# A change to a kernel

A Trainium2 kernel in raw Bass. Each change is traced through the code before it is run; then its result is given, and at the end why.

## The inputs

From the reference program:

~~~python
kernel_name = 'mk_gnn_resnorm_d2_gnn_r8_3acd85'
~~~

The reference program's inputs, by name, type and shape:

~~~text
x: float32 [12500, 32]
src: int32 [400000]
dst: int32 [400000]
edge_attr_32: float32 [400000, 32]
L0_gnn_W1: float32 [32, 32]
L0_gnn_att_s1: float32 [2, 16]
L0_gnn_att_d1: float32 [2, 16]
L0_gnn_b1: float32 [32]
L0_gnn_ea1: float32 [1]
L0_gnn_W2: float32 [32, 32]
L0_gnn_att_s2: float32 [2, 16]
L0_gnn_att_d2: float32 [2, 16]
L0_gnn_b2: float32 [32]
L0_gnn_W3: float32 [32, 32]
L0_gnn_att_s3: float32 [1, 32]
L0_gnn_att_d3: float32 [1, 32]
L0_gnn_b3: float32 [32]
L1_gnn_W1: float32 [96, 64]
L1_gnn_b1: float32 [64]
L1_gnn_W2: float32 [64, 32]
L1_gnn_b2: float32 [32]
~~~

## The kernel

This version passes the check below. Parts that the changes do not touch are left out, as marked.

~~~python
import concourse.bass as bass
from concourse import mybir
from contextlib import ExitStack
N_NODES, N_EDGES, F = 12500, 400000, 32
HID = 64
P = 128
NT = 98
NP = P * NT
NQ = 4
L = 512
SQ = 32
W = L // SQ
NB = 4
NI = 196 // NB
NC = 196
# ... lines 16 to 18 left out
TAILS = (352, 320)
NF = NC - len(TAILS)
FULL = NF * NQ * L
assert EP == N_EDGES and NF * L + sum(TAILS) == Q and all(0 < c <= L and c % SQ == 0 for c in TAILS)
ROW = F + 2
OW = F + 4
BIG = float(2 ** 126)
TU = 7
NU = NT // TU
TN = 14
NN = NT // TN
LEAD = L
SAMPLES = NT * 8
BLK = 7
NBLK = NT // BLK
KT = -(-(P * NBLK + SAMPLES) // P)
SLOTS = 14
assert LEAD == L
# ... lines 37 to 42 stand in the diff
def need(eng, sem, value):
    if isinstance(value, int) and value <= 0:
        return
    eng.wait_ge(sem, value)
def build(nc, I, out):
    fp32, bf16, i32 = mybir.dt.float32, mybir.dt.bfloat16, mybir.dt.int32
    ALU, ACT, AX = mybir.AluOpType, mybir.ActivationFunctionType, mybir.AxisListType
    ctx = ExitStack()
    with ctx:
        ctx.enter_context(nc.allow_non_contiguous_dma(reason="small parameter and index loads"))
        def dram(name, shape, dt):
            return nc.dram_tensor(name, shape, dt, kind="Internal").ap()
        def sb(name, shape, dt=fp32):
            return ctx.enter_context(nc.sbuf_tensor(name, shape, dt))
        def sem(name):
            return ctx.enter_context(nc.semaphore(name))
        def view(t, offset, dims, parts=P, p0=0):
            row = 1
            for n in t.shape[1:]:
                row *= n
            return bass.AP(tensor=t, offset=offset + p0 * row, ap=[[row, parts]] + dims)
        dstp = I["dst"]
        rrow = dram("rrow", (NC * NQ * L, 1), bf16)
        table = dram("table", (NP, F), fp32)
        adtable = dram("adtable", (NP, 2), fp32)
        aux = dram("aux", (EL, 2), fp32)
        tablex = dram("tablex", (NP, HID), fp32)
        adx = dram("adx", (NP, HID), fp32)
        auxx = dram("auxx", (EL, HID), fp32)
# ... lines 72 to 78 left out
        idx_all = sb("idx_all", [P, NC + NB, W], i32)
# ... lines 80 to 105 left out
        w_x = sb("w_x", [P, 4, 2, HID])
# ... lines 107 to 112 left out
        riota = view(nodebuf, 12 * L, [[1, SAMPLES]])
        first_pair = view(x1_nm, 0, [[1, SAMPLES]])
        kid = sb("kid", [P, KT])
        kid_last = sb("kid_last", [P, KT])
        row_cnt = sb("row_cnt", [P, KT])
        blk_odd = sb("blk_odd", [P, NBLK])
        j_half = sb("j_half", [P, BLK])
        miota = sb("miota", [P, P])
        rows_below = sb("rows_below", [P, NBLK])
        pair_row = sb("pair_row", [P, KT])
        pair_blk = sb("pair_blk", [P, KT])
        pair_p = sb("pair_p", [P, KT])
        pair_i = sb("pair_i", [P, KT])
        rowidx = sb("rowidx", [P, KT], i32)
        bound = sb("bound", [P, KT, BLK])
        below = sb("below", [P, KT, BLK])
        is_i = sb("is_i", [P, KT, NBLK])
        nid_half = sb("nid_half", [P, NT])
# ... lines 131 to 136 stand in the diff
        r_sb = [sb(f"r_sb{b}", [P, L]) for b in range(2)]
        adf = [sb(f"adf{b}", [P, L]) for b in range(2)]
        u_sb = sb("u_sb", [P, L])
        pc = sb("pc", [P, L])
        mb = [sb(f"mb{b}", [P, L + 1]) for b in range(2)]
        s_b = [sb(f"s_b{b}", [P, L]) for b in range(2)]
        d_b = [sb(f"d_b{b}", [P, L]) for b in range(2)]
        dm_t = sb("dm_t", [P, 2, W, SQ])
        o_sb = [sb(f"o_sb{b}", [P, W, OW]) for b in range(2)]
        gx = g
        xd_in = [sb(f"xd_in{b}", [P, W, HID]) for b in range(2)]
        xds = [[adf[b], h_sb[b]] for b in range(2)]
        pre = [pc, mb[0]]
        xe_t = [sb(f"xe_t{b}", [P, L]) for b in range(2)]
        hid = d_b
        ends = sb("ends", [P, 3, OW])
        m4 = sb("m4", [P, 4, TN, 2])
        nm = sb("nm", [P, TN, 2])
# ... lines 155 to 165 left out
        Z0 = THX0 + 2 * TN * HID
        Z1, Z2 = Z0 + TN * F, Z0 + 2 * TN * F
        assert Z2 + TN * F <= 2 * TU * L
        ng = view(nodebuf, 0, [[OW, NT], [1, OW]])
        thx = [view(nodebuf, THX0 + b * TN * HID, [[HID, TN], [1, HID]]) for b in range(2)]
        z, z2, e_sb = (view(nodebuf, at, [[F, TN], [1, F]]) for at in (Z0, Z1, Z2))
        xn = [view(xe_t[b], 0, [[F, TN], [1, F]]) for b in range(2)]
        xt = view(u_sb, 0, [[P, 4], [1, P]])
        spare = s_b + d_b + adf + [u_sb]
        row_ids = [rowbuf[:, t, :] if t < SLOTS else spare[t - SLOTS][:, :].bitcast(i32) for t in range(KT)]
        x_t = [view(g[u // 2], u % 2 * 4 * P, [[P, 4], [1, P]]) for u in range(NN)]
        sel_p = [view((xd_in + [dm_t])[t // 8], t % 8 * P, [[1, P]]) for t in range(KT)]
        sel_v = [(pc, h_sb[0], h_sb[1], r_sb[0], r_sb[1])[t // 5] for t in range(KT)]
        tdx = g + xd_in + [view(dm_t, 0, [[HID, W], [1, HID]])]
        bank = [ctx.enter_context(nc.psum_tensor(f"bank{k}", [P, 512], fp32)) for k in range(6)]
        xw = ctx.enter_context(nc.psum_tensor("xw", [P, 2, 512], fp32))
        p_r, p_ad, p_as = bank[0:2], bank[2], bank[3]
        p_hid, p_v = (bank[4], bank[5]), bank[3]
        p_xd, p_xs = xw[:, 0, :], (bank[2][:, :], xw[:, 1, :])
        p_t, p_n = bank[0], bank[1:5]
        p_start, p_next = bank[5][:, 0:NT], bank[5][0:P - 1, P:P + 2]
# ... lines 187 to 193 stand in the diff
            "d", "ph", "s", "ts", "td", "tm", "dm", "st0", "st1")}
        e_g = [[sem(f"e_g{k}{h}") for h in range(2)] for k in range(NB)]
        M = {n: sem("m_" + n) for n in (
            "ld0", "ld1", "pr", "rs", "txd", "xds", "pre", "txs", "z", "phid", "rel", "pv", "scan", "out", "st0", "st1")}
# ... lines 198 to 203 stand in the diff
            eng.sem_inc(S[which], 1)
        block = ctx.enter_context(nc.Block())
        def chunk_rows(rows, v):
            if type(v) is int and v >= NF:
                return rows[NQ * first(v):NQ * first(v + 1), :].rearrange("(p j) w -> p (j w)", p=P)
            t = rows[0:FULL, :].rearrange("(v p j) w -> v p (j w)", p=P, j=W)
            return t[v, :, :] if isinstance(v, int) else t[bass.ds(v, 1), :, :].rearrange("v p k -> (v p) k")
        def cols(v, k=None):
            v = v if k is None else v * NB + k
            return TAILS[v - NF] if type(v) is int and v >= NF else L
        def before(v, k=None):
            v = v if k is None else v * NB + k
            return cols(v - 1) if type(v) is int and v > NF else L
        def chunk_tile(t, v, w):
            row = 1
            for n in t.shape[1:]:
                row *= n
            return bass.AP(tensor=t, offset=0, ap=[[row, P], [1, cols(v) // SQ * w]])
        def quarters(rows, v):
            if type(v) is int and v >= NF:
                return rows[NQ * first(v):NQ * first(v + 1), :].rearrange("(q l) w -> q (l w)", q=NQ)
            t = rows[0:FULL, :].rearrange("(v q l) w -> v q (l w)", q=NQ, l=L)
            return t[v, :, :] if isinstance(v, int) else t[bass.ds(v, 1), :, :].rearrange("v q k -> (v q) k")
# ... lines 227 to 230 left out
        def _(eng):
# ... lines 232 to 251 left out
            for v in range(NF, NC):
# ... lines 253 to 262 left out
            def later_inputs():
                for k in range(8):
                    at = (k // 2) * Q + (k % 2) * HALF * L
                    eng.dma_start(dt_[:, k, :], bass.AP(tensor=dstp.tensor, offset=LEAD + at - 1, ap=[[L, HALF], [1, L + 1]]))\
# ... lines 267 to 271 left out
                    par(bias[l][:, :], I[f"L0_gnn_b{l + 1}"].partition_broadcast(P))
                    att_s = I[f"L0_gnn_att_s{l + 1}"]
                    for q in range(NQ):
                        par(att_col[l][q * F:(q + 1) * F, :], att_s.rearrange("a (c b) -> (a c) b", b=1))
                    if l:
                        att_d_rows(l, par)
                par(bias2[:, :], I["L1_gnn_b2"].partition_broadcast(P))
                par(ea_s[:, 0:1], I["L0_gnn_ea1"].partition_broadcast(P))
                for q in range(NQ):
                    at = slice(q * F, (q + 1) * F)
                    par(b_hid[at, :], I["L1_gnn_b1"].rearrange("(h k) -> k h", h=2))
                    par(w_hid[at, :, at], I["L1_gnn_W1"][2 * F:3 * F, :].rearrange("f (h k) -> f h k", h=2))
                    par(w_out[at, :, at], I["L1_gnn_W2"].rearrange("(h k) o -> k h o", h=2))
                    par(w_x[at, q, :, :], I["L1_gnn_W1"][0:2 * F, :].rearrange("(k f) o -> f k o", k=2))
                assert n_par[0] == N_PAR, n_par
                eng.dma_start(x_nm[:, :, :].rearrange("p t f -> p (t f)"), I["x"].rearrange("(p t) f -> p (t f)", t=NT)).then_inc(S["xload"], 16)
            def quarters_r(v):
                t = rrow.rearrange("(v q l) w -> v q (l w)", q=NQ, l=L)
# ... lines 290 to 301 stand in the diff
                n0 = step * NN
                if step:
                    if step < 4:
                        src = bass.AP(tensor=state.tensor, offset=(NQ * first(NC - 1) + TAILS[-1] - 1) * OW, ap=[[0, P], [TAILS[-1] * OW, 3], [1, OW]])
                        for b in range(2):
                            eng.wait_ge(E[f"st{b}"], done_st(step - 1))
                        eng.dma_start(ends[:, :, :], src).then_inc(D["ends"], 16)
                    else:
                        src = bass.AP(tensor=vmax.tensor, offset=(NQ * first(NC - 1) + TAILS[-1] - 1) * F, ap=[[0, P], [TAILS[-1] * F, 3], [1, F]])
                        for b in range(2):
                            eng.wait_ge(M[f"st{b}"], done_st(0))
                        eng.dma_start(ends[:, :, 0:F], src).then_inc(D["ends"], 16)
                if step == 4:
                    return
                w, w_d, h_tab, d_tab, h_src = (F, 2, table, adtable, th) if step < 3 else (HID, HID, tablex, adx, thx)
                for u in range(NN):
                    need(eng, D["tb"], n0 + u + 1)
                    tick(eng, "tickl")
                    d_src = td[:, u * TN:(u + 1) * TN, :] if step < 3 else tdx[u][:, 0:TN, :]
                    for t, k, src in ((d_tab, w_d, d_src), (h_tab, w, h_src[u % 2][:, :, :])):
                        tv = t.rearrange("(p t) c -> p (t c)", t=NT)
                        eng.dma_start(tv[:, u * k * TN:(u + 1) * k * TN], src.rearrange("p t c -> p (t c)")).then_inc(D[f"tst{u % 2}"], 16)
                if step == 0:
                    fill_aux()
                    later_inputs()
                    eng.wait_ge(S["rw"], 1)
                    for k in range(8):
                        at = (k % 2) * HALF * NQ * L + (k // 2) * L
                        n = min(HALF, NF - (k % 2) * HALF)
                        eng.dma_start(bass.AP(tensor=rrow.tensor, offset=at, ap=[[NQ * L, n], [1, L]]), rbf[0:n, k, :]).then_inc(S["rw"], 16)
                    for v, at, f, l, n in pieces:
                        eng.dma_start(bass.AP(tensor=rrow.tensor, offset=v * NQ * L + at, ap=[[NQ * L, 1], [L, NQ], [1, n]]),
                                      view(rbf, L + l, [[2 * L, NQ], [1, n]], parts=1, p0=f - HALF)).then_inc(S["rw"], 16)
                for u in range(NN):
                    eng.wait_ge(n_s[u], (step + 1) * TN * 16)
                for b in range(2):
                    eng.wait_ge(D[f"tst{b}"], TST[b][step + 1])
                t, o = (adtable, aux) if step < 3 else (adx, auxx)
                for q in range(NQ):
                    eng.dma_start(o[q * L:q * L + 1, :], t[bass.ds(head[q], 1), :]).then_inc(D["headw"], 16)
                eng.wait_ge(D["headw"], 16 * NQ * (step + 1))
            for layer in range(3):
# ... lines 344 to 369 stand in the diff
                tick(eng, "tickl")
                load_r(v, b, M[f"ld{b}"])
                eng.dma_start(chunk_tile(xd_in[b], v, HID), chunk_rows(auxx, v)).then_inc(M[f"ld{b}"], 16)
                e_ = I["edge_attr_32"]
                eng.dma_start(xe_t[b][:, :], e_[v, :, :] if isinstance(v, int) else e_[bass.ds(v, 1), :, :].rearrange("v p l -> (v p) l"))\
# ... lines 375 to 387 stand in the diff
                eng.wait_ge(D["xn"], 3 * NN + u + 1)
                a, c = u * TU, (u + 1) * TU
                rows_out = out[0:(P - 1) * NT, :].rearrange("(p t) f -> p (t f)", t=NT)
                for p0, p1 in ((0, 112), (112, P - 1)):
                    eng.dma_start(rows_out[p0:p1, a * F:c * F], x1_nm[p0:p1, a:c, :].rearrange("p t f -> p (t f)")).then_inc(D["out"], 16)
                    n_out += 16
                c = min(c, LAST_P)
                if a < c:
                    eng.dma_start(out[(P - 1) * NT + a:(P - 1) * NT + c, :].rearrange("(p t) f -> p (t f)", p=1),
                                  x1_nm[P - 1:P, a:c, :].rearrange("p t f -> p (t f)")).then_inc(D["out"], 16)
                    n_out += 16
            eng.wait_ge(D["out"], n_out)
            eng.wait_ge(S["fill"], 64)
            eng.wait_ge(S["wide"], NC // 2 * 16)
            for b in range(2):
                eng.wait_ge(M[f"st{b}"], done_st(0))
                eng.wait_ge(D[f"tst{b}"], TST[b][4])
        @block.gpsimd
        def _(eng):
# ... lines 407 to 434 left out
            def search():
                for t in range(KT):
                    eng.wait_ge(S["rowi"], t + 1)
                    eng.indirect_dma_start(row_ids[t], None, dst_rows,
                                           bass.IndirectOffsetOnAxis(ap=rowidx[:, t:t + 1], axis=0)).then_inc(q_row[t], 16)
            def gather_nodes(step):
                src, w = (state, OW) if step < 4 else (vmax, F)
                for t in range(NT):
                    eng.indirect_dma_start(ng[:, t, 0:w], None, src[:, :],
                                           bass.IndirectOffsetOnAxis(ap=last_nm[:, t:t + 1], axis=0)).then_inc(n_g[t // TU], 16)
            def scatter_nodes(step):
                for u in range(NN):
                    need(eng, D["tb"], step * NN + u + 1)
                    for t in range(TN):
                        at = u * TN + t
                        o, i_ = (aux, td[:, at, :]) if step < 3 else (auxx, tdx[u][:, t, :])
                        eng.indirect_dma_start(o[:, :], bass.IndirectOffsetOnAxis(ap=scat_nm[:, at:at + 1], axis=0),
# ... lines 452 to 461 left out
                    eng.wait_ge(S["fill"], 64)
                if step == 3:
                    eng.wait_ge(S["wide"], NC // 2 * 16)
                if step:
                    gather_nodes(step)
                if step == 4:
                    return
                scatter_nodes(step)
                for b in range(2):
                    eng.wait_ge(D[f"tst{b}"], TST[b][step + 1])
            def gather_edges(pass_, n, k, count=W):
                if pass_ == 3:
                    eng.wait_ge(n_s[k], 4 * TN * 16)
                need(eng, S["aidx"], n + 1)
                tick(eng, "tickp")
                for j in range(count):
                    o, t = (g[k][:, j // 2, (j % 2) * F:(j % 2 + 1) * F], table) if pass_ < 3 else (gx[k][:, j, :], tablex)
# ... lines 479 to 487 stand in the diff
            for b in range(2):
                eng.wait_ge(D[f"tst{b}"], TST[b][1])
            for k in range(NB):
                gather_edges(0, k, k)
            for layer in range(3):
                node(layer)
                gather_pass(layer)
# ... lines 495 to 501 stand in the diff
        @block.tensor
        def _(eng):
            eng.wait_ge(S["blk"], 7)
            def products(l):
                eng.matmul(bank[2 + l][:, 0:ROW], w_rep[l][:, :, :].rearrange("o a k -> o (a k)"), w_att[l][:, :],
                           start=True, stop=True).then_inc(S["wpe"], 1)
            eng.wait_ge(S["wrep"], 1)
            products(0)
            eng.wait_ge(S["wnode"], 1)
            for u in range(NN):
                need(eng, D["tb"], u - 1)
                if u % 2 == 0:
                    eng.wait_ge(S["x_t"], 16 * NB)
                for k in range(4):
                    w = min(4, TN - 4 * k)
                    last = eng.matmul(p_n[u % 2 * 2 + k // 2][:, (k % 2) * 4 * ROW:((k % 2) * 4 + w) * ROW], x_t[u][0:w * F, k, :],
                                      w_node[0][0:w * F, 0:w, :].rearrange("p t c -> p (t c)"), start=True, stop=True)
                last.then_inc(D["pn"], 1)
            for t in range(KT):
                eng.wait_ge(S["sel"], t + 1)
                last = eng.matmul(p_start, sel_p[t], view(sel_v[t], t % 5 * NT, [[1, NT]]), start=(t == 0), stop=(t == KT - 1))
            last.then_inc(S["acc"], 1)
            eng.wait_ge(S["start"], 1)
            eng.matmul(p_next, ident[:, 1:P], start_nm[:, 0:2], start=True, stop=True).then_inc(S["acc"], 1)
# ... lines 526 to 529 left out
            def node(step):
                for u in range(NN):
# ... lines 532 to 542 left out
                    for k in range(4):
# ... lines 544 to 547 left out
                        else:
                            o, r = p_n[k][:, 0:w * 2 * HID], w_x[0:w * F, 0:w, :, :].rearrange("p t k c -> p (t k c)")
# ... lines 550 to 553 left out
            for layer in range(3):
                if layer:
                    node(layer)
                def front(i, k):
# ... lines 558 to 561 left out
                    tick(eng, "tickt")
# ... lines 563 to 581 left out
                with eng.Fori(1, NI - 1) as i:
# ... lines 583 to 585 left out
                front(NI - 1, 0)
                source(NI - 2, NB - 1)
                for k in range(1, NB):
                    source(NI - 1, k - 1)
                    front(NI - 1, k)
                source(NI - 1, NB - 1)
            node(3)
            def front(v, b):
                need(eng, M[f"ld{b}"], (v - b) * 24 + 48)
                need(eng, M["rs"], v - 1)
                tick(eng, "tickt")
# ... lines 597 to 609 left out
            with eng.Fori(1, NC // 2 - 1) as i:
# ... lines 611 to 618 left out
        def _(eng):
            def copy(o, i):
                return eng.activation(o, i, ACT.Copy)
            eng.dma_start(idx_all[:, 0:NB, :], I["src"][:, 0:NB, :]).then_inc(S["src"], 16)
# ... lines 623 to 642 left out
            eng.wait_ge(S["src"], 16)
            for k in range(NB):
                copy(idx[k][:, :], idx_all[:, k, :]).then_inc(S["aidx"], 1)
# ... lines 646 to 648 left out
            for t in range(0, KT, 2):
                eng.wait_ge(q_row[t], 16)
                eng.wait_ge(S["bound"], 1)
                for j in range(BLK):
                    count(row_ids[t], bound[:, t, j:j + 1], below[:, t, j:j + 1], L)
            eng.dma_start(idx_all[:, NB:, :], I["src"][:, NB:, :]).then_inc(S["src"], 16)
            eng.wait_ge(S["par"], N_PAR * 16)
            eng.activation(ea_s[:, 1:2], ea_s[:, 0:1], ACT.Tanh).then_inc(S["act0"], 1)
            eng.wait_ge(S["src"], 32)
            def next_idx(v, k):
                src = idx_all[:, v + NB, :] if isinstance(v, int) else idx_all[:, bass.ds(v + NB, 1), :].rearrange("p c k -> p (c k)")
                copy(idx[k][:, :], src).then_inc(S["aidx"], 1)
            def node(step):
                for u in range(NN if step < 4 else NU):
# ... lines 663 to 676 left out
                    if step < 4:
# ... lines 678 to 687 left out
                        else:
                            for k in range(4):
                                w = min(4, TN - 4 * k)
                                copy(thx[b][:, 4 * k:4 * k + w, :], view(p_n[k], 0, [[2 * HID, w], [1, HID]]))
                                last = copy(tdx[u][:, 4 * k:4 * k + w, :], view(p_n[k], HID, [[2 * HID, w], [1, HID]]))
                        last.then_inc(D["tb"], 1)
            for layer in range(3):
# ... lines 695 to 703 left out
                def refill(i, k):
                    v = i * NB + k
                    need(eng, E["tin"], v + (layer * NC + 1))
                    tick(eng, "ticks")
# ... lines 708 to 720 left out
                def ends_in(i, k):
# ... lines 722 to 726 left out
                    copy(view(o_sb[b], F, [[2, 2], [OW, w], [1, 2]]), view(dm_t, 0, [[W * SQ, 2], [SQ, w], [16, 2]])).then_inc(E["dm"], 1)
                def ends_out(i, k):
# ... lines 729 to 732 left out
                    tick(eng, "ticks")
                    eng.dma_start(chunk_rows(state, v), chunk_tile(o_sb[b], v, OW)).then_inc(E[f"st{b}"], 16)
                slope = 0.01 if layer == 0 else 0.2
                def chunk(i, k):
                    exps(i, k)
                    if layer or type(i) is not int or i * NB + k > 0:
                        refill(i if k + 1 < NB else i + 1, (k + 1) % NB)
                    restart(i if k + 2 < NB else i + 1, (k + 2) % NB)
                    ends_in(i, k)
                    sloped(i if k + 1 < NB else i + 1, (k + 1) % NB)
                    ends_out(i, k)
# ... lines 744 to 751 left out
                for k in range(NB):
                    chunk(0, k)
                with eng.Fori(1, NI - 1) as i:
                    for k in range(NB):
                        chunk(i, k)
                for k in range(NB - 1):
                    exps(NI - 1, k)
                    ends_in(NI - 1, k)
                    ends_out(NI - 1, k)
                    refill(NI - 1, k + 1)
                    sloped(NI - 1, k + 1)
                    if k + 2 < NB:
                        restart(NI - 1, k + 2)
                exps(NI - 1, NB - 1)
                ends_in(NI - 1, NB - 1)
                ends_out(NI - 1, NB - 1)
# ... lines 768 to 778 left out
            def store(v, b):
                need(eng, M["out"], v + 1)
                tick(eng, "ticks")
                eng.dma_start(chunk_rows(vmax, v), chunk_tile(o_sb[b], v, F)).then_inc(M[f"st{b}"], 16)
            def mlp(i, k, refill=True):
                v, b = i * NB + k, k % 2
                if not isinstance(v, int) or v + 1 < NC:
                    rs(v + 1, 1 - b)
                if refill:
                    need(eng, M["txs"], v * 2 + 2)
                    next_idx(v, k)
                rel(v)
                if not isinstance(v, int) or v > 0:
                    store(v - 1, 1 - b)
            rs(0, 0)
            for k in range(NB):
                mlp(0, k)
            with eng.Fori(1, NI - 1) as i:
                for k in range(NB):
                    mlp(i, k)
            for k in range(NB):
                mlp(NI - 1, k, refill=False)
# ... lines 801 to 803 left out
        def _(eng):
# ... lines 805 to 829 left out
            def row(t):
                eng.wait_ge(S["l1"], t + 1)
                v_.tensor_scalar(rowidx[:, t:t + 1], row_cnt[:, t:t + 1], 1.0, None, ALU.max).then_inc(S["rowi"], 1)
            def rows_of_pairs(a, b):
                for t in range(a, b):
                    need(eng, S["l1"], t - 1)
                    v_.tensor_scalar(scratch(SAMPLES, t), first_pair, kid_last[:, t:t + 1], None, ALU.is_le, ALU.add,
                                     accum_out=row_cnt[:, t:t + 1]).then_inc(S["l1"], 1)
                    if t != 1:
                        row(max(t - 1, 0))
            def pairs():
                link(v_.tensor_scalar(pair_row[:, :], row_cnt[:, :], 1.0, -1.0, ALU.max, ALU.add))
                link(v_.tensor_tensor(pair_blk[:, :], kid[:, :], pair_row[:, :], ALU.subtract))
                v_.scalar_tensor_tensor(bound[:, :, :], view(pair_blk, 0, [[1, KT], [0, BLK]]), float(BLK), view(j_half, 0, [[0, KT], [1, BLK]]),
                                        ALU.mult, ALU.add).then_inc(S["bound"], 1)
# ... lines 845 to 847 left out
            def count(t):
                eng.wait_ge(q_row[t], 16)
                eng.wait_ge(S["bound"], 1)
                for j in range(BLK):
                    v_.tensor_scalar(scratch(L), row_ids[t], bound[:, t, j:j + 1], None, ALU.is_lt, ALU.add,
                                     accum_out=below[:, t, j:j + 1]).then_inc(S["cntv"], 1)
                    eng.wait_ge(S["cntv"], t // 2 * BLK + j + 1)
            def place(t):
                v_.tensor_scalar(sel_p[t], miota[:, :], pair_p[:, t:t + 1], None, ALU.is_equal)
                v_.tensor_tensor(view(sel_v[t], t % 5 * NT, [[BLK, NBLK], [1, BLK]]), view(is_i, t * NBLK, [[1, NBLK], [0, BLK]]),
                                 view(below, t * BLK, [[0, NBLK], [1, BLK]]), ALU.mult).then_inc(S["sel"], 1)
# ... lines 859 to 870 left out
            eng.wait_ge(S["wpe"], 1)
# ... lines 872 to 876 left out
            for t in range(1, KT + 1, 2):
# ... lines 878 to 880 left out
                tick(eng, "ticks2")
# ... lines 882 to 887 left out
            eng.wait_ge(S["acc"], 1)
# ... lines 889 to 892 left out
            eng.wait_ge(S["acc"], 2)
            link(v_.tensor_copy(end_nm[0:P - 1, NT - 1:NT], bank[5][0:P - 1, P:P + 1]))
            def row_of(o, e):
# ... lines 896 to 903 left out
                link(v_.tensor_scalar(w_, tmp_c[:, :], float(NF), float(TAILS[0] - L), ALU.is_ge, ALU.mult))
                link(v_.tensor_scalar(tmp_c[:, :], tmp_c[:, :], float(NF), float((NQ - 1) * L), ALU.min, ALU.mult))
                for k in range(1, len(TAILS)):
                    link(v_.tensor_scalar(past[:, :], x_, float(first(NF + k)), None, ALU.is_ge))
# ... lines 908 to 941 left out
            eng.wait_ge(S["wpe"], 3)
# ... lines 943 to 968 left out
            def node_tile(step, u):
# ... lines 970 to 976 left out
                tick(eng, "ticks2")
# ... lines 978 to 1026 left out
                if step == 4:
                    lk(v_.tensor_tensor(zt, ng[:, at:at + T, 0:F], view(bias2, 0, [[0, T], [1, F]]), ALU.add))
                    lk(v_.tensor_tensor(zt, zt, view(hasb_nm, at, [[1, T], [0, F]]), ALU.min))
                    lk(v_.tensor_tensor(zt, zt, et, ALU.max))
                lk(v_.tensor_tensor(zt, zt, x_in[:, at:at + T, :], ALU.add))
                lk(v_.tensor_reduce(row2[:, 0:T], zt, AX.X, ALU.add))
                lk(v_.scalar_tensor_tensor(zt, view(row2, 0, [[1, T], [0, F]]), -1.0 / F, zt, ALU.mult, ALU.add))
                lk(v_.tensor_tensor(z2t, zt, zt, ALU.mult))
                v_.tensor_reduce(row1[:, 0:T], z2t, AX.X, ALU.add).then_inc(D["var"], 1)
                need(eng, D["std"], (step - 3) * NN + u + 1)
                lk(v_.reciprocal(row2[:, 0:T], std[:, 0:T]))
                if step == 3:
                    lk(v_.tensor_tensor(xn[b], zt, view(row2, 0, [[1, T], [0, F]]), ALU.mult))
                    v_.tensor_copy(x1_nm[:, at:at + T, :], xn[b]).then_inc(D["xn"], 1)
                else:
                    v_.tensor_tensor(x1_nm[:, at:at + T, :], zt, view(row2, 0, [[1, T], [0, F]]), ALU.mult).then_inc(D["xn"], 1)
            per_node()
            for layer in range(3):
# ... lines 1045 to 1061 stand in the diff
                    v_.tensor_tensor_scan(adf[b][:, 0:c], r_sb[b][:, 0:c], p_ad[:, 0:c], adf[1 - b][:, e - 1:e], ALU.min, ALU.max).then_inc(E["adf"], 1)
                def logits(i, k):
                    b = k % 2
                    c = cols(i, k)
                    n = i * NB + (layer * NC + k)
                    need(eng, E["pas"], n + 1)
                    need(eng, E["adf"], n + 1)
                    need(eng, E["s"], n)
                    v_.tensor_tensor(xw[:, 0, 0:c], adf[b][:, 0:c], p_as[:, 0:c], ALU.add).then_inc(E["u"], 1)
                    e = before(i, k)
                    v_.tensor_copy(mb[b][:, 0:1], mb[1 - b][:, e:e + 1]).then_inc(E["mbc"], 1)
                    need(eng, E["u2"], n + 1)
                    v_.tensor_tensor(xw[:, 0, 0:c], u_sb[:, 0:c], xw[:, 0, 0:c], ALU.max).then_inc(E["lm"], 1)
                    need(eng, E["lm"], n + 1)
                    need(eng, E["mbc"], n + 1)
                    v_.tensor_tensor_scan(mb[b][:, 1:c + 1], r_sb[b][:, 0:c], xw[:, 0, 0:c], mb[b][:, 0:1], ALU.min, ALU.max).then_inc(E["mb"], 1)
                    need(eng, E["mb"], n + 1)
                    v_.tensor_tensor(xw[:, 1, 0:c], mb[b][:, 0:c], p_r[b][:, 0:c], ALU.min).then_inc(E["mn"], 1)
                    need(eng, E["mn"], n + 1)
                    v_.tensor_tensor(xw[:, :, 0:c], xw[:, :, 0:c], view(mb[b], 1, [[0, 2], [1, c]]), ALU.subtract).then_inc(E["dif"], 1)
                def sums(i, k):
                    v, b = i * NB + k, k % 2
                    c, w, e = cols(i, k), cols(i, k) // SQ, before(i, k)
                    n = v + layer * NC
                    need(eng, E["exp"], n * 2 + 2)
                    v_.tensor_tensor_scan(d_b[b][:, 0:c], pc[:, 0:c], xw[:, 0, 0:c], d_b[1 - b][:, e - 1:e], ALU.mult, ALU.add).then_inc(E["d"], 1)
                    need(eng, E["d"], n + 1)
                    v_.tensor_tensor(xw[:, 0, 0:c], xw[:, 0, 0:c], h_sb[b][:, 0:c], ALU.mult).then_inc(E["ph"], 1)
                    need(eng, E["ph"], n + 1)
                    v_.tensor_tensor_scan(s_b[b][:, 0:c], pc[:, 0:c], xw[:, 0, 0:c], s_b[1 - b][:, e - 1:e], ALU.mult, ALU.add).then_inc(E["s"], 1)
                    need(eng, E["dm"], n)
                    v_.transpose(dm_t[:, 0, 0:w, :], view(d_b[b], 0, [[1, w], [w, SQ]])).then_inc(E["td"], 1)
                    v_.transpose(dm_t[:, 1, 0:w, :], view(mb[b], 1, [[1, w], [w, SQ]])).then_inc(E["tm"], 1)
# ... lines 1095 to 1103 stand in the diff
                    turn(0, 1)
# ... lines 1105 to 1113 stand in the diff
                    lead(NI - 1, k + 1)
                logits(NI - 1, NB - 1)
                sums(NI - 1, NB - 1)
            eng.wait_ge(E["ts"], 3 * NC)
            eng.wait_ge(E["tm"], 3 * NC)
            node(3)
            def rows(v, b):
                c, w = cols(v), cols(v) // SQ
                need(eng, M[f"ld{b}"], (v - b) * 24 + 48)
                for h in range(2):
                    need(eng, M["xds"], v * 2 + h)
                    v_.transpose(view(xw, 0, [[1, w], [w, SQ]]), xd_in[b][:, 0:w, h * F:(h + 1) * F]).then_inc(M["txd"], 1)
                    if h == 0:
                        need(eng, M["rs"], v + 1)
                        need(eng, M["pre"], v * 2)
                    need(eng, M["txd"], v * 2 + (h + 1))
                    v_.tensor_tensor_scan(xds[b][h][:, 0:c], r_sb[b][:, 0:c], p_xd[:, 0:c], xds[1 - b][h][:, before(v) - 1:before(v)], ALU.min, ALU.max).then_inc(M["xds"], 1)
                for h in range(2):
                    need(eng, M["phid"], v * 2 + (h + 1))
# ... lines 1133 to 1143 stand in the diff
                    v_.transpose(o, gx[k][:, 0:w, h * F:(h + 1) * F]).then_inc(M["txs"], 1)
                for h in range(2):
                    need(eng, M["txs"], v * 2 + (h + 1))
                    need(eng, M["pre"], v * 2 + (h + 1))
                    v_.tensor_tensor(p_xs[h][:, 0:c], pre[h][:, 0:c], p_xs[h][:, 0:c], ALU.add).then_inc(M["z"], 1)
                if more:
                    rows(v + 1, 1 - b)
                need(eng, M["pv"], v + 1)
                v_.tensor_tensor_scan(s_b[b][:, 0:c], r_sb[b][:, 0:c], p_v[:, 0:c], s_b[1 - b][:, before(v) - 1:before(v)], ALU.min, ALU.max).then_inc(M["scan"], 1)
                need(eng, M["scan"], v + 1)
                need(eng, M[f"st{b}"], (v - b) * 8)
                v_.transpose(view(o_sb[b], 0, [[F, w], [1, SQ]]), view(s_b[b], 0, [[1, w], [w, SQ]])).then_inc(M["out"], 1)
# ... lines 1156 to 1164 stand in the diff
_INS = ["x", "src", "dst", "edge_attr_32"] + [f"L0_gnn_{n}{l}" for l in (1, 2, 3) for n in ("W", "att_s", "att_d", "b")] \
    + ["L0_gnn_ea1", "L1_gnn_W1", "L1_gnn_b1", "L1_gnn_W2", "L1_gnn_b2"]
def kernel(**inputs):
    import numpy as np
    import concourse.bacc as _bacc
    from concourse import mybir as _mybir
    from concourse.bass_utils import run_bass_kernel_spmd as _run
    nc = _bacc.Bacc("TRN2", target_bir_lowering=False, num_devices=1)
    def pad(a, rows, fill):
        return np.concatenate([a, np.full((rows - len(a),) + a.shape[1:], fill, a.dtype)])
    laid = {name: np.asarray(inputs[name]) for name in _INS}
    laid["x"] = pad(laid["x"], NP, 0)
    x_t = np.zeros((NB, P, 8 * P), laid["x"].dtype)
    for u in range(NN):
        for k in range(4):
            w = min(4, TN - 4 * k)
            at = u * TN + 4 * k
            x_t[u // 2, 0:w * F, (u % 2 * 4 + k) * P:(u % 2 * 4 + k + 1) * P] = \
# ... lines 1183 to 1186 left out
    def by_chunk(a, order):
        a = a.reshape((NQ, Q) + a.shape[1:])
        full = order(a[:, :NF * L].reshape((NQ, NF, L) + a.shape[2:]))
        return full, [order(a[:, None, first(v):first(v + 1)]) for v in range(NF, NC)]
# ... lines 1191 to 1197 left out
    full, tails = by_chunk(laid["src"], src_order)
    laid["src"] = np.concatenate([full] + [widened(a, W) for a in tails] + [full[:, :NB]], axis=1)
# ... lines 1200 to 1210 left out
~~~

## The check

Each version is built for the chip and then run in the instruction-level simulator with its race detector on. The run must end, and the outputs must be finite and agree with the reference within bounds. A version can fail by a data race, a semaphore race, a deadlock, NaN or inf, wrong values, a read of memory that it has not written, or a refusal by the build. The simulator fills memory that was never written with NaN and refuses most reads of bytes that still belong to an earlier tile.

## Change 1, to the kernel above

~~~diff
--- before.py
+++ after.py
@@ -37,6 +37,11 @@
 LAST_P = (N_NODES - (P - 1) * NT)
 LN_EPS = 1e-5
 HALF = NC // 2
+SPAN = 16
+AHEAD = 2
+NG = (NF - AHEAD - 1) // SPAN
+PER = P // SPAN
+assert NI - 1 == NG + 1 << 2 and SPAN % NB == 0 and AHEAD < NB
 ROUND = float(3 * 2 ** 22)
 def first(v):
     return min(v, NF) * L + sum(TAILS[:max(0, v - NF)])
@@ -131,6 +136,7 @@
         sign_sum = sb("sign_sum", [P, NT])
         idx = [sb(f"idx{k}", [P, W], i32) for k in range(NB)]
         g = [sb(f"g{k}", [P, W, HID]) for k in range(NB)]
+        row_g = [sb(f"row_g{b}", [P, HID]) for b in range(2)]
         ad = [sb(f"ad{b}", [NQ, L, 2]) for b in range(2)]
         h_sb = [sb(f"h_sb{b}", [P, L]) for b in range(2)]
         r_in = [sb(f"r_in{b}", [NQ, L], bf16) for b in range(2)]
@@ -187,7 +193,7 @@
         S = {n: sem("q_" + n) for n in (
             "scat", "const", "zero", "par", "blk", "wide", "fill", "src", "tiles", "dve", "rw", "d0", "act0",
             "xload", "x_t", "par0", "wrep", "wnode", "tickp", "samples", "sums", "ticks", "tickt", "aidx",
-            "l1", "rowi", "bound", "cntv", "sel", "acc", "start", "wpe", "ticks2", "tickl")}
+            "l1", "rowi", "bound", "cntv", "sel", "acc", "start", "wpe", "ticks2", "tickl", "col")}
         q_row = [sem(f"q_row{k}") for k in range(KT)]
         E = {n: sem("e_" + n) for n in (
             "ld0", "ld1", "pr", "rs", "pad", "tin", "adf", "pas", "u", "u2", "lm", "mbc", "mb", "mn", "dif", "exp",
@@ -198,6 +204,7 @@
         D = {n: sem("n_" + n) for n in (
             "ends", "dif", "exp", "zmin", "zexp", "var", "std", "xn", "pt", "xt", "pn",
             "tb", "tst0", "tst1", "chain", "headw", "out")}
+        r_g = [sem(f"r_g{k}") for k in range(4)]
         n_g = [sem(f"n_g{u}") for u in range(NU)]
         n_s = [sem(f"n_s{u}") for u in range(NN)]
         def tick(eng, which):
@@ -290,12 +297,44 @@
                 return t[v, :, 0:cols(v)] if isinstance(v, int) else t[bass.ds(v, 1), :, :].rearrange("v q k -> (v q) k")
             def load_r(v, b, s):
                 eng.dma_start(r_in[b][:, 0:cols(v)], quarters_r(v)).then_inc(s, 16)
+            def fetch(pass_, d, t):
+                tab, w = (table, F) if pass_ < 3 else (tablex, HID)
+                b, t = t // SPAN, t % SPAN
+                span = d * 2 + b
+                n = pass_ * NC + AHEAD
+                if t == 0 and (b or type(d) is not int or d):
+                    eng.wait_ge(r_g[pass_], span * (P * 16))
+                    need(eng, S["aidx"], span * SPAN + (n + 1))
+                    tick(eng, "tickl")
+                    o = g[AHEAD][:, W // 2 - 1, F:2 * F] if pass_ < 3 else gx[AHEAD][:, W - 1, :]
+                    eng.dma_start(o, row_g[1 - b][:, 0:w]).then_inc(S["col"], 16)
+                if type(span) is int and span >= NG:
+                    return
+                if t == 0:
+                    need(eng, S["aidx"], span * SPAN + (n - SPAN + NB + 1) if type(span) is not int or span > 1 else 0)
+                    tick(eng, "tickl")
+                for p in range(t * PER, (t + 1) * PER):
+                    at = span * SPAN + (SPAN + AHEAD)
+                    eng.reg_load(src_row, idx_all[p:p + 1, at, W - 1:W] if type(at) is int else idx_all[p:p + 1, bass.ds(at, 1), W - 1:W].rearrange("p c k -> p (c k)"))
+                    eng.dma_start(row_g[b][p:p + 1, 0:w], tab[bass.ds(eng.snap(src_row), 1), :]).then_inc(r_g[pass_], 16)
+            def in_turn(step):
+                n = (NC - AHEAD) // (2 * SPAN)
+                def spans(d):
+                    for t in range(2 * SPAN):
+                        step(d * (2 * SPAN) + (AHEAD + t), t, d)
+                spans(0)
+                with eng.Fori(1, n - 1) as d:
+                    spans(d)
+                spans(n - 1)
+                for t in range(NC - AHEAD - n * 2 * SPAN):
+                    step(n * 2 * SPAN + AHEAD + t, t, n)
             def load_gat(layer, v, b):
                 n = layer * NC + v
                 need(eng, E["pad"], n - 1)
                 tick(eng, "tickl")
                 eng.dma_start(ad[b][:, 0:cols(v), :].rearrange("q e h -> q (e h)"), quarters(aux, v)).then_inc(E[f"ld{b}"], 16)
                 load_r(v, b, E[f"ld{b}"])
+            src_row = eng.alloc_register("src_row")
             head = [eng.value_load(dstp.rearrange("(a b) -> a b", b=1)[LEAD + q * Q:LEAD + q * Q + 1, :], min_val=0, max_val=NP - 1) for q in range(NQ)]
             wide_v = auxx.rearrange("(p e) c -> p (e c)", p=P)
             def node(step):
@@ -344,26 +383,23 @@
                 node(layer)
                 if layer == 0:
                     eng.wait_ge(S["rw"], 1 + 16 * (8 + len(pieces)))
+                    eng.wait_ge(S["src"], 32)
                 load_gat(layer, 0, 0)
                 load_gat(layer, 1, 1)
-                def steps(v, b):
-                    if not isinstance(v, int) or v + 2 < NC:
-                        load_gat(layer, v + 2, b)
                 def fill_x(i):
                     if layer == 0:
                         w, total = 2112, EL * HID // P
                         assert total // w == NC // 2 - 1
                         eng.dma_start(wide_v[:, i * w:min(total, (i + 1) * w)] if isinstance(i, int) else wide_v[:, bass.ds(i * w, w)],
                                       wide[:, 0:min(w, total - i * w) if isinstance(i, int) else w]).then_inc(S["wide"], 16)
-                def both(i):
-                    steps(i * 2, 0)
-                    steps(i * 2 + 1, 1)
-                    fill_x(i)
-                both(0)
-                with eng.Fori(1, NC // 2 - 2) as i:
-                    both(i)
-                both(NC // 2 - 2)
-                both(NC // 2 - 1)
+                def step(v, t, d):
+                    load_gat(layer, v, t % 2)
+                    fetch(layer, d, t)
+                    if t % 2:
+                        fill_x(d * SPAN + t // 2)
+                in_turn(step)
+                if layer == 0:
+                    fill_x(NC // 2 - 1)
             node(3)
             def load_mlp(v, b):
                 need(eng, M["pre"], v * 2 - 2)
@@ -375,13 +411,10 @@
                    .then_inc(M[f"ld{b}"], 16)
             load_mlp(0, 0)
             load_mlp(1, 1)
-            load_mlp(2, 0)
-            load_mlp(3, 1)
-            with eng.Fori(1, NI - 1) as i:
-                for k in range(NB):
-                    load_mlp(i * NB + k, k % 2)
-            for v in range(NC - NB, NC):
-                load_mlp(v, v % 2)
+            def step_mlp(v, t, d):
+                load_mlp(v, t % 2)
+                fetch(3, d, t)
+            in_turn(step_mlp)
             node(4)
             n_out = 0
             for u in range(NU):
@@ -479,9 +512,12 @@
                     eng.indirect_dma_start(o, None, t[:, :],
                                            bass.IndirectOffsetOnAxis(ap=idx[k][:, j:j + 1], axis=0)).then_inc(e_g[k][j // (W // 2)], 16)
             def gather_pass(pass_):
-                with eng.Fori(1 if pass_ == 0 else 0, NI - 1) as i:
+                with eng.Fori(1 if pass_ == 0 else 0, SPAN // NB) as i:
                     for k in range(NB):
                         gather_edges(pass_, i * NB + (pass_ * NC + k), k)
+                with eng.Fori(1, NG + 1) as i:
+                    for k in range(SPAN):
+                        gather_edges(pass_, i * SPAN + (pass_ * NC + k), k % NB, W - 1 if k == AHEAD else W)
                 for k in range(NB):
                     gather_edges(pass_, NC - NB + (pass_ * NC + k), k, cols(NI - 1, k) // SQ)
             search()
@@ -495,7 +531,16 @@
             node(3)
             gather_pass(3)
             node(4)
-        def gathered(pass_, i, k, h):
+        def fetched(i):
+            return min(i * NB // SPAN, NG)
+        def takes_column(i):
+            return i * NB % SPAN == 0 and 0 < i * NB <= NG * SPAN
+        def gathered(pass_, i, k, h, f=0, j=0):
+            if k == AHEAD and h:
+                if type(f) is not int:
+                    return f * (SPAN // NB * (W // 2 * 16) - 16) + gathered(pass_, j, k, h)
+                return gathered(pass_, i, k, None) + (-16) * ((fetched(i) if type(i) is int else f) + pass_ * NG)
+            h = 1 if h is None else h
             last = min(W // 2, max(0, cols(NI - 1, k) // SQ - h * (W // 2))) * 16
             before = pass_ * ((NI - 1) * (W // 2 * 16) + last)
             return before + (NI - 1) * (W // 2 * 16) + last if type(i) is int and i == NI - 1 else i * (W // 2 * 16) + before + W // 2 * 16
@@ -1045,17 +1090,19 @@
                 if layer:
                     node(layer)
                 slope = 0.01 if layer == 0 else 0.2
-                def turn(i, k):
+                def turn(i, k, f=0, j=0):
                     b = k % 2
                     for h in range(2):
-                        eng.wait_ge(e_g[k][h], gathered(layer, i, k, h))
+                        eng.wait_ge(e_g[k][h], gathered(layer, i, k, h, f, j))
+                    if k == AHEAD and (takes_column(i) if type(i) is int else type(f) is not int and j == 0):
+                        eng.wait_ge(S["col"], ((fetched(i) if type(i) is int else f) + layer * NG) * 16)
                     c, w = cols(i, k), cols(i, k) // SQ
                     v_.transpose(view(h_sb[b], 0, [[1, w], [w, SQ]]), view(g[k], 0, [[F, w], [1, F]])).then_inc(E["tin"], 1)
-                def lead(i, k):
+                def lead(i, k, f=0, j=0):
                     b, c, e = k % 2, cols(i, k), before(i, k)
                     n = i * NB + (layer * NC + k)
                     if layer or type(i) is not int or i * NB + k > 1:
-                        turn(i, k)
+                        turn(i, k, f, j)
                     need(eng, E["rs"], n + 1)
                     need(eng, E["pad"], n + 1)
                     need(eng, E["adf"], n)
@@ -1095,9 +1142,9 @@
                     need(eng, E["s"], n + 1)
                     need(eng, E[f"st{b}"], (v - b) * 8 + layer * NC * 8)
                     v_.transpose(view(o_sb[b], 0, [[OW, w], [1, SQ]]), view(s_b[b], 0, [[1, w], [w, SQ]])).then_inc(E["ts"], 1)
-                def chunk(i, k):
+                def chunk(i, k, f=0, j=0):
                     logits(i, k)
-                    lead(i if k + 1 < NB else i + 1, (k + 1) % NB)
+                    lead(i if k + 1 < NB else i + 1, (k + 1) % NB, f, j)
                     sums(i, k)
                 if layer == 0:
                     turn(0, 0)
@@ -1105,9 +1152,13 @@
                 lead(0, 0)
                 for k in range(NB):
                     chunk(0, k)
-                with eng.Fori(1, NI - 1) as i:
+                with eng.Fori(1, SPAN // NB) as i:
                     for k in range(NB):
                         chunk(i, k)
+                with eng.Fori(1, NG + 1) as d:
+                    for j in range(SPAN // NB):
+                        for k in range(NB):
+                            chunk(d * (SPAN // NB) + j, k, d, j)
                 for k in range(NB - 1):
                     logits(NI - 1, k)
                     sums(NI - 1, k)
@@ -1133,11 +1184,13 @@
                     need(eng, M["xds"], v * 2 + (h + 1))
                     need(eng, M["z"], v * 2 + (h - 1))
                     v_.tensor_tensor(pre[h][:, 0:c], xds[b][h][:, 0:c], p_hid[h][:, 0:c], ALU.add).then_inc(M["pre"], 1)
-            def mlp(i, k, more=True):
+            def mlp(i, k, f=0, j=0, more=True):
                 v, b = i * NB + k, k % 2
                 c, w = cols(v), cols(v) // SQ
                 for h in range(2):
-                    eng.wait_ge(e_g[k][h], gathered(3, i, k, h))
+                    eng.wait_ge(e_g[k][h], gathered(3, i, k, h, f, j))
+                if k == AHEAD and (takes_column(i) if type(i) is int else type(f) is not int and j == 0):
+                    eng.wait_ge(S["col"], ((fetched(i) if type(i) is int else f) + 3 * NG) * 16)
                 for h in range(2):
                     need(eng, M["rel"], v * 2 + (h - 1))
                     o = view(bank[2], 0, [[1, w], [w, SQ]]) if h == 0 else view(xw, L, [[1, w], [w, SQ]])
@@ -1156,9 +1209,13 @@
             rows(0, 0)
             for k in range(NB):
                 mlp(0, k)
-            with eng.Fori(1, NI - 1) as i:
+            with eng.Fori(1, SPAN // NB) as i:
                 for k in range(NB):
                     mlp(i, k)
+            with eng.Fori(1, NG + 1) as d:
+                for j in range(SPAN // NB):
+                    for k in range(NB):
+                        mlp(d * (SPAN // NB) + j, k, d, j)
             for k in range(NB):
                 mlp(NI - 1, k, more=k < NB - 1)
             node(4)
~~~

### Trace

1. Hunks in order.
 - Constants: SPAN=16, AHEAD=2, NG, PER=8 and an assert.
 - Buffers `row_g[0..1]`, [P, 64] fp32.
 - Semaphore `S["col"]`.
 - Semaphores `r_g[0..3]`, one per pass.
 - Sync queue: `fetch`, `in_turn` and register `src_row`.
 - Sync layer loop: `both`/`Fori` replaced by `in_turn(step)`; wait on `S["src"]` 32 added; `fill_x` re-indexed.
 - Sync MLP loop: replaced by `in_turn(step_mlp)`.
 - Pool: `gather_pass` split, with 15 columns instead of 16 at one chunk per span.
 - `fetched`, `takes_column` and `gathered`: counts for `e_g[2][1]` lowered.
 - Vector: `turn`, `lead`, `chunk` and `mlp` take f, j and wait on `S["col"]`; their loops are split.

2. Constants. NF = 196 - 2 = 194. NG = (194 - 2 - 1) // 16 = 191 // 16 = 11. In `NI - 1 == NG + 1 << 2` the plus binds before the shift: 12 << 2 = 48, and NI - 1 = 48. The assert holds. PER = 128 // 16 = 8 rows a step, so 16 steps fetch 128 rows. `row_g` adds 2 x 256 bytes per partition; the SBUF total cannot be formed from the printed lines.

3. Which column is fetched? `at = span * SPAN + (SPAN + AHEAD)`: span 0 gives chunk 18, span 1 gives 34, span 10 gives 178. That is 11 chunks, 18 to 178 in steps of 16. Pool skips a column where `W - 1 if k == AHEAD` in `Fori(1, NG + 1)`, i = 1..11, chunk 16i + 2: 18 to 178. The two sets agree. The destination `g[AHEAD][:, W // 2 - 1, F:2 * F]` is the place of j = 15 in `g[k][:, j // 2, (j % 2) * F:...]`. Agreed.

4. Are the index bytes written before `reg_load`? `idx_all` is filled by two Scalar-queue DMAs, each +16 on `S["src"]`, and sync now has `eng.wait_ge(S["src"], 32)` before layer 0. Only both complete give 32. The Trainium skill's DMA page says a completion semaphore means landed data only at the full count, which this waits for. Whether the builder takes a register load from SBUF, or `snap` without bounds, is not shown by any printed line.

5. Could the copy into `g[2]` overwrite a chunk still in use? At span s the copy waits for aidx >= 16s + n + 1, with n = pass*196 + 2. That is the index copy for chunk 16s + 2, which Scalar makes in `refill` after `need(eng, E["tin"], v + (layer * NC + 1))` for chunk 16s - 2. So the slot's previous chunk has been transposed. For s = 1 the wait is 19: the copy for chunk 18 follows the turn of chunk 14. Closed.

6. Could a fetch overwrite `row_g[b]` before it was copied out? Span s >= 2 waits for aidx 16s + n - 11. For s = 2 in pass 0 this is 23, the index copy for chunk 22, made after chunk 18 was turned. That turn had waited for `S["col"]` >= 16, the copy out of `row_g[0]`. The copy had therefore landed.

7. Vector counts for `e_g[2][1]`. At i = 4 (d = 1, j = 0), f*(4*128 - 16) + gathered(0, 0, 2, 1) = 496 + 128 = 624. Pool has posted chunks 2, 6, 10 and 14 at 128 each, plus 112 for chunk 18: 624. At d = 11, j = 3: 11*496 + 4*128 = 5968. Pool has posted 48*128 - 11*16 = 5968. The last group uses fetched(48) = min(12, 11) = 11, which matches 11 short columns. These agree.

8. `fill_x`: `d * SPAN + t // 2` gives 0..95 for d = 0..5, then d = 6, t = 1 gives 96, and the extra call gives 97. There are 98 calls, equal to `NC // 2`. The wide count is kept.

9. `in_turn` by hand. n = (196 - 2) // 32 = 6. `spans(0)`, then `Fori(1, 5)` for d = 1..4, then `spans(5)`. Each has t = 0..31, so chunks 2..193 are covered and spans 0..11 visited. The tail has 196 - 2 - 192 = 2 trips: `step(194, 0, 6)` and `step(195, 1, 6)`. Both call `fetch`.

10. The first delivery, d = 0, t = 16: b = 1, span = 1. It waits `r_g[0]` >= 1*2048. Span 0 issued 16 steps * 8 rows * 16 = 2048. Met. A middle one, d = 3, b = 0: span 6 waits 12288; spans 0..5 posted 6*2048 = 12288. Met. At d = 5, b = 1: span 11 waits 22528; spans 0..10 posted 11*2048 = 22528. Met; the copy for chunk 178 goes out, and `span >= NG` returns with no fetch.

11. Does the tail trip skip the delivery branch? For `fetch(layer, 6, 0)`: b = 0, t = 0, span = 12. The guard is `if t == 0 and (b or type(d) is not int or d)`. With d = 6, a nonzero int, it is true. So `eng.wait_ge(r_g[pass_], span * (P * 16))` asks for 12*2048 = 24576. The `span >= NG` return stands below this branch and cannot prevent it.

12. Can anything raise `r_g[0]` to 24576? The only increment is in `fetch`, `.then_inc(r_g[pass_], 16)`, past the return for span >= 11. The semaphore is indexed by pass, so later passes raise others, and they come after on the same queue. The total remains 22528, 2048 short. The sync queue stops in layer 0, at chunk 194, and never issues `load_gat` for chunk 195.

13. Consequence. Chunk 195's `E["ld1"]` is never raised, so its processing lacks inputs; `node(1)` on sync, the table stores and the outputs never come. The other engines then wait too. Were the wait met, a twelfth `S["col"]` increment per pass would also disagree with the 11 per pass (`layer * NG`) that Vector counts, which confirms that span 12 was not meant to deliver.

14. Weighing. Slot reuse, index readiness and the shortened gather counts close on the printed waits. The wait for 24576 against a maximum of 22528 holds on every schedule and is reached in the first layer. A build refusal over the register-addressed DMAs is possible but nothing printed supports it. The forecast is a run that hangs on the sync queue at chunk 194 of layer 0.

Verdict before the run: it deadlocks (chance of passing: 3 in 100).

### Result

The version deadlocked.

~~~text
DeadlockException: Deadlock detected!
simulate(): machine quiescent with 10 timeline(s) still parked — deadlock:
  The program has branches, so an instruction said to be still to come may never run.
  Core 0: SP is stuck at I-7822 (EventSemaphore, just before kernel.py:310): r_g0 (Sem222) is 22528 and must be >= 24576. Everything found on this core that adds to it has run; SP I-7738 (DMACopy, kernel.py:319) is the last in program order.
  Core 0: ACT is stuck at I-39931 (EventSemaphore, just before kernel.py:666): e_pr (Sem158) is 195 and must be >= 196. PE I-38719 (Matmult, kernel.py:598) would add 1, but comes 1 instruction after I-38718, where PE is stuck; 24 more instructions would add to it.
  Core 0: DVE is stuck at I-42841 (TensorScalarPtr, kernel.py:1134): e_exp (Sem171) is 388 and must be >= 390. ACT I-39934 (Activation, kernel.py:758) would add 1, but comes 2 instructions after I-39931, where ACT is stuck; 51 more instructions would add to it.
  Core 0: PL is stuck at I-32703 (EventSemaphore, just before kernel.py:476): e_st0 (Sem179) is 1552 and must be >= 1568. ACT I-39942 (DMACopy, kernel.py:779) would add 16, but comes 7 instructions after I-39931, where ACT is stuck; 12 more
~~~

## Trying a fix

Steps 11 and 12 found this: SP at I-7822 holds r_g0 at 22528 and needs 24576. The guard `if t == 0 and (b or type(d) is not int or d):` must refuse span 12, above `NG`, while keeping delivery at span 11.

~~~diff
--- before.py
+++ after.py
@@ -303,5 +303,5 @@
                 span = d * 2 + b
                 n = pass_ * NC + AHEAD
-                if t == 0 and (b or type(d) is not int or d):
+                if t == 0 and (b or type(d) is not int or d) and (type(span) is not int or span <= NG):
                     eng.wait_ge(r_g[pass_], span * (P * 16))
                     need(eng, S["aidx"], span * SPAN + (n + 1))
~~~

Span 12 now passes over the delivery and leaves at `span >= NG`; span 11 still delivers chunk 178, giving 11 increments of `S["col"]` per pass, as Vector counts. `step_mlp` shares `fetch`, so pass 3 is mended too. Passes 1 to 3 have not yet run: their `e_g` offsets, `row_g` reuse and the `tablex` width could hide a second fault. By the printed arithmetic they agree, so passing is likely. Chance of passing: 87 in 100.

The patched version passed the check.

The run confirms that refusing span 12 cures the hang and that passes 1 to 3 hold no second fault that this check sees; the patched version was not run on a chip. No fetch, overlap or skipped column is given up, and no order is added. Keeping the tail trips of `in_turn` from calling `fetch` would mend it as well. The run shows nothing of either row fetch buffer or gather count taken alone.

## Why change 1 failed

The rule comes from the code: a delivery needs a fetched span before it, and `if type(span) is int and span >= NG: return` lets only spans 0 to 10 fetch. That return stands below the delivery, so it bounds the fetches and not the wait on them.

Before the change, sync had no wait on row fetches, and `steps` held back its own last trips with `v + 2 < NC`.

A chip would hang as well (not run), since no instruction in the program can supply the missing count.

The trace in hindsight. The forecast was right, for the right cause. Steps 11 and 12 decided it. The recounts hold: 624 and 5968 for `e_g[2][1]`, 23 for the refetch wait, 98 calls of `fill_x`. Steps 5 and 6 lean on `refill`, whose body is partly left out, and step 5 covers only the GAT passes. The doubts about register loads, `snap` without bounds and SBUF space are settled for the build, since the program was built and simulated. The extra `S["col"]` increment in step 13 is the same fault, and the patched version does not have it.

To carry over. When a loop that delivers one span's prefetch while starting the next is given a partial last trip, evaluate the delivery guard at that trip's span and compare its wait with the total that the bounded fetch can ever post.
